# A change to a kernel

A Trainium2 kernel in raw Bass. Each change is traced through the code before it is run; then its result is given, and at the end why.

## The inputs

From the reference program:

~~~python
kernel_name = 'mk_flamingo_gated_d1_seqx_r4_7e499d'
~~~

The reference program's inputs, by name, type and shape:

~~~text
x: float32 [16, 128, 512]
ctx_2048: float32 [16, 128, 512]
g_xattn: float32 [1]
g_ffn: float32 [1]
L0_xattn_gamma: float32 []
L0_ffn_down_w: float32 [512, 256]
L0_ffn_down_b: float32 [256]
L0_ffn_up_w: float32 [256, 512]
L0_ffn_up_b: float32 [512]
L0_ffn_router_w: float32 [512, 8]
L0_ffn_router_b: float32 [8]
L0_ffn_shared_w1: float32 [256, 256]
L0_ffn_shared_b1: float32 [256]
L0_ffn_shared_w2: float32 [256, 256]
L0_ffn_shared_b2: float32 [256]
L0_ffn_core_w: float32 [512, 512]
L0_ffn_core_b: float32 [512]
L0_ffn_e0_w1: float32 [256, 256]
L0_ffn_e0_b1: float32 [256]
L0_ffn_e0_w2: float32 [256, 256]
L0_ffn_e0_b2: float32 [256]
L0_ffn_e1_w1: float32 [256, 512]
L0_ffn_e1_b1: float32 [512]
L0_ffn_e1_w2: float32 [512, 256]
L0_ffn_e1_b2: float32 [256]
L0_ffn_e2_w1: float32 [256, 768]
L0_ffn_e2_b1: float32 [768]
L0_ffn_e2_w2: float32 [768, 256]
L0_ffn_e2_b2: float32 [256]
L0_ffn_e3_w1: float32 [256, 1024]
L0_ffn_e3_b1: float32 [1024]
L0_ffn_e3_w2: float32 [1024, 256]
L0_ffn_e3_b2: float32 [256]
L0_ffn_e4_w1: float32 [256, 256]
L0_ffn_e4_b1: float32 [256]
L0_ffn_e4_w2: float32 [256, 256]
L0_ffn_e4_b2: float32 [256]
L0_ffn_e5_w1: float32 [256, 512]
L0_ffn_e5_b1: float32 [512]
L0_ffn_e5_w2: float32 [512, 256]
L0_ffn_e5_b2: float32 [256]
L0_ffn_e6_w1: float32 [256, 768]
L0_ffn_e6_b1: float32 [768]
L0_ffn_e6_w2: float32 [768, 256]
L0_ffn_e6_b2: float32 [256]
L0_ffn_e7_w1: float32 [256, 1024]
L0_ffn_e7_b1: float32 [1024]
L0_ffn_e7_w2: float32 [1024, 256]
L0_ffn_e7_b2: float32 [256]
~~~

## The kernel

This version passes the check below. Parts that the changes do not touch are left out, as marked.

~~~python
from contextlib import ExitStack
import numpy as np
import concourse.bass as bass
from concourse import mybir
F32 = mybir.dt.float32
F16 = mybir.dt.float16
U32 = mybir.dt.uint32
ALU = mybir.AluOpType
ACT = mybir.ActivationFunctionType
AX = mybir.AxisListType
P = 128
B, D, L = 16, 128, 512
NH, DH = 8, 16
QUADS = NH // 2
LB = L // P
SCALE = DH ** -0.5
EPS = 1e-5
HID = [256, 512, 768, 1024, 256, 512, 768, 1024]
E = len(HID)
LAT = 256
NT = sum(HID) // P
COST_LAMBDA = 1e-7
TILES = [h // P for h in HID] + [LAT // P]
FIRST = [sum(TILES[:e]) for e in range(E + 1)]
NTS = sum(TILES)
C_W1 = 0
C_W2 = C_W1 + NTS * LAT
C_DOWN = C_W2 + NTS * LAT
C_CORE = C_DOWN + LB * LAT
C_UP = C_CORE + LB * L
NCOL = C_UP + 2 * L
WCH = NCOL // B
R_ZERO = 127
R_MAX = 127
K_ID, K_M1, K_M2, K_ME, K_MO, K_PH, K_IOTA, K_COST, K_E = 0, 128, 256, 384, 385, 386, 388, 396, 428
NCONST = 460
class Tally:
    def __init__(self, sem, step=1):
        self.sem, self.step, self.value, self.at = sem, step, 0, {}
    def plan(self, *key, n=1):
        self.value += self.step * n
        self.at[key] = self.value
class Clock:
    def __init__(self, eng, period, setup, apart=False):
        self.eng, self.turn, self.period, self.setup = eng, None, period, setup
        self.apart = apart
    def wait(self, tally, *key, apart=False):
        if key not in tally.at:
            assert self.turn is None and key[0] < 0
            return
        v = tally.at[key]
        if self.turn is not None:
            later = (key[0] + self.period,) + key[1:]
            v = v + self.turn * (tally.at[later] - v)
            if apart or self.apart:
                v = self.eng.to_reg(v)
                self.eng.wait_ge(self.setup.sem, self.setup.value)
        self.eng.wait_ge(tally.sem, v)
    def index(self, n):
        return n if self.turn is None else n + self.turn * self.period
def pack(inputs):
    f = lambda a: np.asarray(a)
    kt = lambda w: f(w).reshape(-1, P, f(w).shape[1]).transpose(1, 0, 2)
    g = lambda n: inputs["L0_ffn_" + n]
    experts = [f"e{e}_" for e in range(E)] + ["shared_"]
    w1 = [kt(g(n + "w1")).reshape(P, 2, -1, P).transpose(0, 2, 1, 3).reshape(P, -1) for n in experts]
    w2 = [kt(g(n + "w2")).reshape(P, -1) for n in experts]
    rest = [kt(g(n)).reshape(P, -1) for n in ("down_w", "core_w", "up_w")]
    wall = np.ascontiguousarray(np.concatenate(w1 + w2 + rest, 1))
    col = lambda n: f(g(n)).reshape(-1, P).T
    bcol = np.ascontiguousarray(np.concatenate(
        [col(n + "b1") for n in experts] + [col("down_b")], 1))
    b2 = np.zeros((P, LAT), np.float32)
    for e in range(E):
        b2[e] = f(g(f"e{e}_b2"))
    b2[E] = f(g("shared_b2"))
    rw = np.zeros((P, LB, 32), np.float32)
    rw[:, :, :E] = kt(g("router_w"))
    return wall, bcol, b2, rw
def constants():
    c = np.zeros((P, NCONST), np.float32)
    c[:, K_ID:K_ID + P] = np.eye(P)
    for q in range(4):
        c[32 * q:32 * q + E, K_M1:K_M1 + E] = 1 - np.eye(E)
    c[0:E, K_M2:K_M2 + E] = 1
    c[E, K_M2 + E] = 0.1
    even = (np.arange(P) % 32) < DH
    c[:, K_ME], c[:, K_MO] = even, ~even
    c[:, K_PH] = -0.5
    c[:, K_IOTA:K_IOTA + E] = np.arange(E)
    c[:, K_COST:K_COST + 4 * E] = np.tile(np.float32(COST_LAMBDA) * np.array([2 * LAT * h for h in HID], np.float32), 4)
    c[:, K_E:K_E + 4 * E] = np.e
    return c
def program(nc, x, ctx_kv, gx, gf, gamma, wall, bcol, b2, rw, rb, upb, coreb, const, ones, out):
    att = nc.dram_tensor("att_scratch", [B, P, L], F32, kind="Internal").ap()
    sq = nc.dram_tensor("q_scratch", [B, 2, P, L], F16, kind="Internal").ap()
    sk = nc.dram_tensor("k_scratch", [B, 2, P, L], F16, kind="Internal").ap()
    sd = nc.dram_tensor("den_scratch", [B, 2, NH, L], F32, kind="Internal").ap()
    with ExitStack() as whole:
        ps = lambda n, s, c: c.enter_context(nc.psum_tensor(n, s, F32))
        sb = lambda n, s, d=F32, c=whole: c.enter_context(nc.sbuf_tensor(n, s, d))
        sem = lambda n: whole.enter_context(nc.semaphore(n))
        keep = {
            "cst": sb("cst", [P, NCONST]), "whi": sb("whi", [P, NCOL], F16), "wlo": sb("wlo", [P, NCOL], F16),
            "gate": sb("gate", [P, 6]),
            "X": sb("X", [P, G4, L]), "XA": sb("XA", [P, G4, L]), "u": sb("u", [P, G4, L]),
        }
        with ExitStack() as c:
            parts_a, ends = attention(nc, c, keep, sb, ps, sem, x, ctx_kv, gx, gf, gamma, wall, const, ones, att, sq, sk, sd)
        with ExitStack() as c:
            parts_b = ffn(nc, c, keep, sb, ps, sem, ends, x, att, bcol, b2, rw, rb, upb, coreb, out)
            block = c.enter_context(nc.Block())
            def both(name):
                def run(eng):
                    tail, rest = parts_b[name](eng)
                    parts_a[name](eng, tail)
                    rest()
                return run
            block.sync(both("sync"))
            block.tensor(both("tensor"))
            block.scalar(both("scalar"))
            block.vector(both("vector"))
            block.gpsimd(both("gpsimd"))
def attention(nc, c, keep, sb, ps, sem, x, ctx_kv, gx, gf, gamma, wall, const, ones, att, sq, sk, sd):
    cst, whi, wlo, gate = keep["cst"], keep["whi"], keep["wlo"], keep["gate"]
    ident = cst[:, K_ID:K_ID + P]
    A = lambda n, s, d=F32: sb(n, s, d, c)
    X, XA, u = keep["X"], keep["XA"], keep["u"]
    xt = [X[:, i, :] for i in range(2)]
    ct = [X[:, 2 + i, :] for i in range(2)]
    wst = [v[:, :, :].rearrange("p t q -> p (t q)")[:, 0:WCH] for v in (XA, u)]
    stacks = lambda i: [A(f"{n}{i}", [P, 2, QUADS, L], F16) for n in ("QS", "KS")] + [A(f"VT{i}", [P, LB, 2, QUADS, 32])]
    pair = [stacks(0)]
    qhl = [A(f"qhl{i}", [P, 2, L], F16) for i in range(2)]
    khl = [A(f"khl{i}", [P, 2, L], F16) for i in range(2)]
    qf, stats = A("qf", [P, L]), A("stats", [P, 6])
    pair.append(stacks(1))
    QS, KS, VT = zip(*pair)
    mx = A("mx", [P, 32])
    mrow = A("mrow", [16, P], F16)
    Pb = [A(f"P{i}", [P, L]) for i in range(8)]
    mv = [A(f"mv{i}", [P, 2]) for i in range(2)]
    ln = [A(f"ln{i}", [P, 4]) for i in range(2)]
    U = [A(f"U{g}", [P, L]) for g in range(2)]
    tn = A("tn", [P, L])
    cme = A("cme", [P, 2])
    dc, rc = A("dc", [P, NH * L // P]), A("rc", [P, NH * L // P])
    rd = A("rd", [P, L])
    ao = [A(f"ao{i}", [P, L]) for i in range(2)]
    nat = [ps(f"nat{i}", [P, 2, L], c) for i in range(2)]
    ring = [ps(f"ring{i}", [P, L], c) for i in range(3)]
    pv = ps("pv", [P, L], c)
    T = lambda n, step=1: Tally(sem(n), step)
    t_cst, t_gates, t_one, t_vt, t_gate = T("a_cst", 16), T("a_gates", 16), T("a_ones", 16), T("a_vt"), T("a_gate")
    t_set = [T(f"a_set{i}") for i in range(2)]
    t_x, t_c, t_wl = ([T(f"{n}_in{i}", 16) for i in range(2)] for n in ("x", "ctx", "w"))
    t_sq, t_sk = T("q_out", 16), T("k_out", 16)
    t_stk = [T(f"stack_in{g}", 16) for g in range(2)]
    t_m = [T(f"max_row_in{g}", 16) for g in range(2)]
    t_ds, t_dc, t_rs, t_rb = T("den_out", 16), T("den_in", 16), T("recip_out", 16), T("recip_in", 16)
    t_st = T("att_out", 16)
    t_nat, t_ring, t_pv = T("pe_nat"), T("pe_ring"), T("pe_pv")
    t_use, t_ev = T("act_ring"), T("act_evac")
    t_wh = T("act_whi")
    t_max, t_dve, t_pool = T("dve_max"), T("dve_small"), T("pool")
    t_cst.plan("all")
    STEPS, BEHIND = 8, 8
    def pe_jobs(w):
        jobs = []
        for s in range(STEPS):
            t, n = divmod(STEPS * w + s - BEHIND, STEPS)
            for half in range(2):
                if w < B:
                    jobs.append(("nat", w, 2 * s + half))
                if 0 <= t < B:
                    jobs += [("st", t, n, 2 * half), ("st", t, n, 2 * half + 1)]
            t, n = divmod(STEPS * w + s - BEHIND - 1, STEPS)
            if 0 <= t < B:
                jobs.append(("pv", t, n))
            if s == 0 and 1 <= w <= B:
                jobs.append(("m", w - 1, 1))
            if s == 1 and w < B:
                jobs += [("vt", w, 0), ("vt", w, 1)]
            if s == 5 and w < B:
                jobs.append(("m", w, 0))
        return jobs
    WINDOWS = range(B + 2)
    ring_keys = []
    for w in WINDOWS:
        for kind, *key in pe_jobs(w):
            if kind == "nat":
                t_nat.plan(*key); t_max.plan(*key)
            elif kind == "pv":
                t_pv.plan(*key)
                if key[1] % 4 == 3:
                    t_ev.plan(key[0], key[1] // 4)
            else:
                k = (key[0], kind, *key[1:])
                ring_keys.append(k)
                t_ring.plan(*k); t_use.plan(*k)
    place = {k: n for n, k in enumerate(ring_keys)}
    def dve_small(w):
        return ([(w + 1, "stats"), (w + 1, "aggr")] if w + 1 < B else []) + \
               ([(w - 2, "recip")] if w >= 2 else [])
    def pool_jobs(w):
        jobs = []
        if w + 1 < B:
            keys, queries = ("kh", "kl"), ("negm", "veps", "rstd", "rs", "qf", "qh", "ql")
            jobs += [(w + 1, n) for n in (queries + keys if w < 0 else keys + queries)]
        if w >= 2:
            jobs += [(w - 2, n) for n in ("na", "nb", "num")]
        if 0 <= w < B:
            jobs += [(w, "wlo")]
        if w >= 2:
            jobs += [(w - 2, "att")]
        return jobs
    for w in range(-1, B + 2):
        for k in dve_small(w):
            t_dve.plan(*k)
        for k in pool_jobs(w):
            t_pool.plan(*k)
        if w + 1 < B:
            for t_ in (t_x[(w + 1) % 2], t_c[(w + 1) % 2], t_sq, t_sk):
                t_.plan(w + 1)
            for g in range(2):
                t_stk[g].plan(w + 1, n=6)
        if 0 <= w < B:
            t_wl[w % 2].plan(w)
            t_wh.plan(w)
            for g in range(2):
                t_m[g].plan(w)
        if w >= 2:
            t_ds.plan(w - 2, n=2)
            t_rb.plan(w - 2)
            for t_ in (t_dc, t_rs, t_st):
                t_.plan(w - 2)
    def over_windows(eng, body, tail, apart=False):
        ck = Clock(eng, 2, t_cst, apart)
        for w in range(-1, 4):
            body(ck, w)
        with eng.Fori(0, (B - 6) // 2) as turn:
            ck.turn = turn
            body(ck, 4)
            body(ck, 5)
        ck.turn = None
        for w in range(B - 2, B + 2):
            tail.get(w, lambda: None)()
            body(ck, w)
    def sync(sp, tail):
        def stack(ck, b, g, side):
            scr, dst, parts, stored = ((sq, QS[b % 2], (0, 1, 0), t_sq), (sk, KS[b % 2], (0, 0, 1), t_sk))[side]
            ck.wait(stored, b)
            ck.wait(t_ring, b - 2, "st", 4 * g + 3, 3)
            if b < 2:
                sp.wait_ge(t_set[b].sem, 2)
            for n, part in enumerate(parts):
                src = scr[ck.index(b), part].rearrange("(j g d) q -> g d j q", g=2, d=DH)[g]
                sp.dma_start(dst[DH * n:DH * n + DH, g, :, :], src).then_inc(t_stk[g].sem, 16)
        def row_of_ones(i):
            sp.wait_ge(t_set[i].sem, 2)
            sp.dma_start(KS[i][R_MAX:R_MAX + 1, :, :, :].rearrange("o g j q -> o (g j q)"), ones).then_inc(t_one.sem, 16)
        def load_x(ck, b):
            ck.wait(t_pool, b - 2, "qf")
            sp.dma_start(xt[b % 2], x[ck.index(b)]).then_inc(t_x[b % 2].sem, 16)
        def load_ctx(ck, b):
            ck.wait(t_pool, b - 2, "kl")
            ck.wait(t_ring, b - 2, "vt", 1)
            sp.dma_start(ct[b % 2], ctx_kv[ck.index(b)]).then_inc(t_c[b % 2].sem, 16)
        def load_weights(ck, n):
            ck.wait(t_pool, n - 2, "wlo")
            sp.dma_start(wst[n % 2], wall[:, bass.ds(ck.index(n) * WCH, WCH)]).then_inc(t_wl[n % 2].sem, 16)
        def body(ck, w):
            b, t = w + 1, w - 2
            if w < 0:
                load_x(ck, 0)
                sp.dma_start(cst[:, :], const).then_inc(t_cst.sem, 16)
                load_ctx(ck, 0)
                for dst, src in ((gate[:, 0:1], gx.partition_broadcast(P)),
                                 (gate[:, 1:2], gf.partition_broadcast(P)), (gate[:, 2:3], gamma.partition_broadcast(P))):
                    sp.dma_start(dst, src).then_inc(t_gates.sem, 16)
                load_x(ck, 1)
                load_ctx(ck, 1)
                load_weights(ck, 0)
            if 0 <= w < B - 2:
                load_x(ck, w + 2)
            if 0 <= w < B - 1:
                load_weights(ck, w + 1)
            if t >= 0:
                ck.wait(t_ev, t, 1)
                for g in range(2):
                    r = DH * (1 - g)
                    sp.dma_start(sd[ck.index(t), 0].rearrange("(j g) q -> g j q", g=2)[g], U[g][r:P:32, :]).then_inc(t_ds.sem, 16)
            if 0 <= w < B - 2:
                load_ctx(ck, w + 2)
            if t >= 0:
                ck.wait(t_ds, t)
                ck.wait(t_dve, t - 1, "recip")
                sp.dma_start(dc[:, :], sd[ck.index(t), 0].rearrange("h (s q) -> (h s) q", s=P // NH)).then_inc(t_dc.sem, 16)
            if b < B:
                for side in ((0, 1) if w < 0 else (1, 0)):
                    scr, parts, t_, last = ((sq, qhl, t_sq, "ql"), (sk, khl, t_sk, "kl"))[side]
                    ck.wait(t_pool, b, last)
                    sp.dma_start(scr[ck.index(b)].rearrange("t p q -> p t q"), parts[b % 2][:, :, :]).then_inc(t_.sem, 16)
                stack(ck, b, 0, 0 if w < 0 else 1)
                stack(ck, b, 0, 1 if w < 0 else 0)
            if t >= 0:
                ck.wait(t_dve, t, "recip")
                sp.dma_start(sd[ck.index(t), 1].rearrange("h (s q) -> (h s) q", s=P // NH), rc[:, :]).then_inc(t_rs.sem, 16)
                ck.wait(t_rs, t)
                ck.wait(t_pool, t - 1, "att")
                sp.dma_start(rd[:, :], sd[ck.index(t), 1].unsqueeze(1).broadcast_to([NH, DH, L])).then_inc(t_rb.sem, 16)
                ck.wait(t_pool, t, "att")
                sp.dma_start(att[ck.index(t)], ao[t % 2][:, :]).then_inc(t_st.sem, 16)
            if b < B:
                stack(ck, b, 1, 1)
                stack(ck, b, 1, 0)
            if w < 0:
                row_of_ones(0)
                row_of_ones(1)
        over_windows(sp, body, tail, apart=True)
    def tensor(pe, tail):
        pe.wait_ge(t_cst.sem, 16)
        def ring_free(ck, key):
            n = place[key] - 3
            if n >= 0:
                ck.wait(t_use, *ring_keys[n])
        def body(ck, w):
            if w < 0:
                return
            for kind, b, *rest in pe_jobs(w):
                i = b % 2
                if kind == "nat":
                    k, = rest
                    g, j = k // 8, k % 8 // 2
                    if k % 8 == 0:
                        ck.wait(t_stk[g], b)
                    ck.wait(t_max, *((b, k - 2) if k >= 2 else (b - 1, k + 14)))
                    for h in range(2):
                        q0 = (2 * (k % 2) + h) * P
                        m = pe.matmul(nat[k % 2][:, h, :], QS[i][0:R_ZERO, g, j, q0:q0 + P], KS[i][0:R_ZERO, g, j, :],
                                      start=True, stop=True)
                    m.then_inc(t_nat.sem, 1)
                elif kind == "st":
                    s, j = rest
                    g, lb = s // 4, s % 4
                    if lb == 0 and j == 0:
                        ck.wait(t_m[g], b)
                        if b == 0 and g == 0:
                            pe.wait_ge(t_one.sem, 16 * 2)
                    key = (b, "st", s, j)
                    ring_free(ck, key)
                    pe.matmul(ring[place[key] % 3][:, :], KS[i][0:R_MAX + 1, g, j, lb * P:lb * P + P],
                              QS[i][0:R_MAX + 1, g, j, :], start=True, stop=True).then_inc(t_ring.sem, 1)
                elif kind == "pv":
                    s, = rest
                    g, lb = s // 4, s % 4
                    if s == 0:
                        ck.wait(t_use, b, "vt", 1)
                    if lb == 0:
                        ck.wait(t_ev, *((b, 0) if g else (b - 1, 1)))
                    ck.wait(t_use, b, "st", s, 3)
                    for j in range(QUADS):
                        m = pe.matmul(pv[32 * j:32 * j + 32, :], VT[i][:, lb, g, j, :], Pb[4 * (s % 2) + j][:, :],
                                      start=(lb == 0), stop=(lb == 3))
                    m.then_inc(t_pv.sem, 1)
                elif kind == "m":
                    g, = rest
                    key = (b, "m", g)
                    ck.wait(t_max, b, 8 * g + 7)
                    ring_free(ck, key)
                    pe.transpose(ring[place[key] % 3][0:16, 0:P], mx[:, 16 * g:16 * g + 16], ident).then_inc(t_ring.sem, 1)
                else:
                    a, = rest
                    key = (b, "vt", a)
                    if a == 0:
                        ck.wait(t_c[b % 2], b)
                    ring_free(ck, key)
                    for n in range(2):
                        lb = 2 * a + n
                        m = pe.transpose(ring[place[key] % 3][:, n * P:n * P + P], ct[i][:, lb * P:lb * P + P], ident)
                    m.then_inc(t_ring.sem, 1)
        over_windows(pe, body, tail)
    def scalar(act, tail):
        act.wait_ge(t_gates.sem, 16 * 3)
        act.activation(gate[:, 3:5], gate[:, 0:2], ACT.Tanh).then_inc(t_gate.sem, 1)
        act.wait_ge(t_vt.sem, 2)
        def max_row(ck, b, g):
            ck.wait(t_use, b, "m", g)
            act.dma_start(QS[b % 2][R_MAX:R_MAX + 1, g, :, :].rearrange("o j q -> o (j q)").rearrange("o (r p) -> o r p", p=P),
                          mrow[:, :]).then_inc(t_m[g].sem, 16)
        def body(ck, w):
            if w < 0:
                return
            row = None
            for kind, b, *rest in pe_jobs(w):
                i = b % 2
                if kind == "nat":
                    n, piece = rest[0] // 2 - 3, WCH // 4
                    if rest[0] % 2 == 0 and 0 <= n < 4:
                        if n == 0:
                            ck.wait(t_wl[w % 2], w)
                        m = act.copy(whi[:, bass.ds(ck.index(w) * WCH + n * piece, piece)], wst[w % 2][:, n * piece:(n + 1) * piece])
                        if n == 3:
                            m.then_inc(t_wh.sem, 1)
                    continue
                if kind == "pv":
                    s, = rest
                    if s % 4 == 3:
                        g = s // 4
                        ck.wait(t_pv, b, s)
                        ck.wait(t_pool, b - 1, "nb")
                        ck.wait(t_ds, b - 1)
                        act.copy(U[g][:, :], pv[:, :]).then_inc(t_ev.sem, 1)
                    continue
                key = (b, kind, *rest)
                bank = ring[place[key] % 3]
                ck.wait(t_ring, *key)
                if kind == "st":
                    s, j = rest
                    if j == 0:
                        ck.wait(t_pv, *((b, s - 2) if s >= 2 else (b - 1, s + 6)))
                    act.activation(Pb[4 * (s % 2) + j][:, :], bank[:, :], ACT.Exp).then_inc(t_use.sem, 1)
                    if row:
                        max_row(ck, *row)
                        row = None
                elif kind == "m":
                    g, = rest
                    if g == 1:
                        ck.wait(t_m[0], b)
                    else:
                        ck.wait(t_m[1], b - 1)
                    act.mul(mrow[:, :], bank[0:16, 0:P], -1.0).then_inc(t_use.sem, 1)
                    row = b, g
                else:
                    a, = rest
                    src = bank[:, 0:2 * P].rearrange("p (l j g d) -> p l g j d", l=2, g=2, d=DH)
                    for g in range(2):
                        m = act.copy(VT[i][:, 2 * a:2 * a + 2, g, :, DH * g:DH * g + DH], src[:, :, g, :, :])
                    m.then_inc(t_use.sem, 1)
            if row:
                max_row(ck, *row)
        over_windows(act, body, tail)
    def vector(dve, tail):
        dve.memset(KS[0][:, :, :, :], 0.0).then_inc(t_set[0].sem, 1)
        def small(ck, b, what):
            i = b % 2
            if what == "stats":
                ck.wait(t_x[b % 2], b)
                dve.bn_stats(stats[:, :], xt[i]).then_inc(t_dve.sem, 1)
            elif what == "aggr":
                ck.wait(t_dve, b, "stats", apart=True)
                dve.bn_aggr(mv[i][:, :], stats[:, :]).then_inc(t_dve.sem, 1)
            else:
                ck.wait(t_dc, b)
                ck.wait(t_rs, b - 1)
                dve.reciprocal(rc[:, :], dc[:, :]).then_inc(t_dve.sem, 1)
        def body(ck, w):
            todo = dve_small(w)
            if w < 0:
                small(ck, *todo.pop(0))
                small(ck, *todo.pop(0))
                dve.memset(QS[0][:, :, :, :], 0.0).then_inc(t_set[0].sem, 1)
            if 0 <= w < B:
                for k in range(16):
                    ck.wait(t_nat, w, k)
                    dve.tensor_reduce(mx[:, 2 * k:2 * k + 2], nat[k % 2][:, :, :], AX.X, ALU.max).then_inc(t_max.sem, 1)
                    if todo and (k in (1, 2) and todo[0][1] != "recip" or k == 9):
                        small(ck, *todo.pop(0))
            for job in todo:
                small(ck, *job)
            if w < 0:
                dve.memset(KS[1][:, :, :, :], 0.0).then_inc(t_set[1].sem, 1)
                dve.memset(QS[1][:, :, :, :], 0.0).then_inc(t_set[1].sem, 1)
        over_windows(dve, body, tail)
    def gpsimd(pool, tail):
        for i in range(2):
            pool.memset(VT[i][:, :, :, :, :], 1.0).then_inc(t_vt.sem, 1)
        pool.wait_ge(t_cst.sem, 16)
        def job(ck, b, what):
            i = b % 2
            done = lambda ins: ins.then_inc(t_pool.sem, 1)
            v, m = ln[i], mv[i]
            if what == "na":
                ck.wait(t_ev, b, 1)
                ck.wait(t_pool, b - 1, "att")
                done(pool.tensor_scalar(tn[:, :], U[0][:, :], cme[:, 0:1], 1.0, ALU.mult, ALU.mult))
            elif what == "nb":
                ck.wait(t_st, b - 2)
                done(pool.tensor_scalar(ao[i][:, :], U[1][:, :], cme[:, 1:2], 1.0, ALU.mult, ALU.mult))
            elif what == "num":
                ck.wait(t_pool, b, "nb")
                done(pool.tensor_tensor(tn[:, :], tn[:, :], ao[i][:, :], ALU.add))
            elif what == "att":
                ck.wait(t_rb, b)
                ck.wait(t_pool, b, "num")
                done(pool.tensor_tensor(ao[i][:, :], tn[:, :], rd[:, :], ALU.mult))
            elif what == "negm":
                ck.wait(t_dve, b, "aggr")
                done(pool.tensor_scalar(v[:, 0:1], m[:, 0:1], -1.0, None, ALU.mult))
            elif what == "veps":
                done(pool.tensor_scalar(v[:, 1:2], m[:, 1:2], EPS, None, ALU.add))
            elif what == "rstd":
                ck.wait(t_pool, b, "veps")
                done(pool.tensor_tensor(v[:, 2:3], v[:, 1:2], cst[:, K_PH:K_PH + 1], ALU.pow))
            elif what == "rs":
                ck.wait(t_pool, b, "rstd")
                done(pool.tensor_scalar(v[:, 3:4], v[:, 2:3], SCALE, None, ALU.mult))
            elif what == "qf":
                ck.wait(t_pool, b, "rs")
                done(pool.tensor_scalar(qf[:, :], xt[i], v[:, 0:1], v[:, 3:4], ALU.add, ALU.mult))
            elif what == "qh":
                ck.wait(t_pool, b, "qf")
                ck.wait(t_sq, b - 2)
                done(pool.tensor_scalar(qhl[i][:, 0, :], qf[:, :], 1.0, 1.0, ALU.mult, ALU.mult))
            elif what == "ql":
                ck.wait(t_pool, b, "qh")
                done(pool.tensor_tensor(qhl[i][:, 1, :], qf[:, :], qhl[i][:, 0, :], ALU.subtract))
            elif what == "kh":
                ck.wait(t_c[b % 2], b)
                ck.wait(t_sk, b - 2)
                done(pool.tensor_scalar(khl[i][:, 0, :], ct[i], 1.0, 1.0, ALU.mult, ALU.mult))
            elif what == "kl":
                ck.wait(t_pool, b, "kh")
                done(pool.tensor_tensor(khl[i][:, 1, :], ct[i], khl[i][:, 0, :], ALU.subtract))
            elif what == "wlo":
                ck.wait(t_wh, b)
                cols = bass.ds(ck.index(b) * WCH, WCH)
                done(pool.tensor_tensor(wlo[:, cols], wst[i], whi[:, cols], ALU.subtract))
        def body(ck, w):
            for k in pool_jobs(w):
                tail.get(k, lambda: None)()
                job(ck, *k)
            if w < 0:
                pool.wait_ge(t_gate.sem, 1)
                pool.tensor_tensor(gate[:, 5:6], gate[:, 3:4], gate[:, 2:3], ALU.mult).then_inc(t_gate.sem, 1)
                pool.wait_ge(t_gate.sem, 2)
                pool.tensor_scalar(cme[:, 0:2], cst[:, K_ME:K_ME + 2], gate[:, 5:6], None, ALU.mult).then_inc(t_gate.sem, 1)
                pool.wait_ge(t_gate.sem, 3)
        over_windows(pool, body, tail, apart=True)
    def free_stacks(eng):
        eng.wait_ge(t_ring.sem, t_ring.at[B - 2, "st", 7, 3])
    def free_early(eng):
        eng.wait_ge(t_ring.sem, t_ring.at[B - 2, "st", 7, 3])
        eng.wait_ge(t_pv.sem, t_pv.at[B - 2, 7])
        eng.wait_ge(t_sq.sem, t_sq.value)
        eng.wait_ge(t_sk.sem, t_sk.value)
    def free_products(eng):
        eng.wait_ge(t_pv.sem, t_pv.value)
        eng.wait_ge(t_use.sem, t_use.value)
        eng.wait_ge(t_ev.sem, t_ev.value)
    def free_hosts(eng):
        eng.wait_ge(t_pool.sem, t_pool.at[B - 1, "wlo"])
        eng.wait_ge(t_ring.sem, t_ring.at[B - 1, "vt", 1])
    def free_all(eng):
        eng.wait_ge(t_st.sem, t_st.value)
    def stored(eng, b):
        eng.wait_ge(t_st.sem, t_st.at[b,])
    def scores_read(eng):
        eng.wait_ge(t_max.sem, t_max.value)
    return ({"sync": sync, "tensor": tensor, "scalar": scalar, "vector": vector, "gpsimd": gpsimd},
            {"stacks": free_stacks, "early": free_early, "products": free_products, "hosts": free_hosts, "all": free_all,
             "stored": stored, "scores": scores_read})
ORDER = [3, 7, E, 2, 6, 1, 5, 0, 4]
SEQ = [(e, n) for e in ORDER for n in range(TILES[e])]
G4 = 4
NG = B // G4
def ffn(nc, c, keep, sb, ps, sem, ends, x, att, bcol, b2, rw, rb, upb, coreb, out):
    cst, whi, wlo, gate = keep["cst"], keep["whi"], keep["wlo"], keep["gate"]
    ident = cst[:, K_ID:K_ID + P]
    A = lambda n, s, d=F32: sb(n, s, d, c)
    X, XA, u = keep["X"], keep["XA"], keep["u"]
    uh, ul = A("uh", [P, LB, L], F16), A("ul", [P, LB, L], F16)
    bc, b2s, rws = A("bc", [P, NTS + 2]), A("b2s", [P, LAT]), A("rws", [P, LB, 32])
    rbb, tb, lp = A("rbb", [P, G4, E]), A("tb", [P, L]), A("lp", [P, L])
    gb, zs, Z = A("gb", [P, NT]), A("zs", [P, LAT]), A("Z", [P, LAT])
    st, mv, lnv = A("st4", [P, G4, 6]), A("mv4", [P, G4, 2]), A("ln4", [P, 2, G4])
    uf = A("uf", [P, LB, L])
    gbs = XA[:, :, :].rearrange("p t q -> p (t q)").bitcast(F16)
    gbh, gbl = (gbs[:, k * NT * 32:(k + 1) * NT * 32].rearrange("p (n c) -> p n c", c=32) for k in range(2))
    gf_, gh, gl = A("gf", [P, 2, L]), A("gh", [P, 2, L], F16), A("gl", [P, 2, L], F16)
    lg, pe_, pp, t8, t8i = A("lg", [P, G4, E]), A("pexp", [P, G4, E]), A("pp", [P, G4, E]), A("top", [P, G4, 8]), A("topi", [P, G4, 8], U32)
    red = A("red", [P, 8, G4])
    tif, m1, m2 = A("tif", [P, G4, 2]), A("m1", [P, G4, E]), A("m2", [P, G4, E])
    Gp, GT = A("Gp", [P, G4, P]), A("GT", [P, L])
    af = [A(f"af{i}", [P, L]) for i in range(3)]
    ah = [A(f"ah{i}", [P, L], F16) for i in range(3)]
    al = [A(f"al{i}", [P, L], F16) for i in range(3)]
    acc = A("acc", [P, G4, LAT])
    guh, gul = A("guh", [P, LB, L], F16), A("gul", [P, LB, L], F16)
    XB = A("XB", [P, G4, L])
    oh, ol = A("oh", [P, 2, L], F16), A("ol", [P, 2, L], F16)
    Y = [ps(f"Y{i}", [P, G4, LAT], c) for i in range(2)]
    H = [ps(f"H{i}", [P, L], c) for i in range(4)]
    T = lambda n, step=1: Tally(sem(n), step)
    t_in, t_xx, t_o = T("f_in", 16), T("f_x", 16), T("f_out", 16)
    t_in.plan("all", n=6)
    t_pe, t_act, t_dve, t_pool = T("f_pe"), T("f_act"), T("f_dve"), T("f_pool")
    NA = len(SEQ)
    LAG = 2
    PE_FRONT = {29: ("lg", 0), 30: ("lt", 0), 31: ("h", 0), 33: ("h", 1)}
    pe_ops = []
    for n in range(NA + LAG):
        if n < NA:
            pe_ops.append(("a", n))
        if n == 3:
            pe_ops.append(("gt", 0))
        if n >= LAG:
            pe_ops.append(("y", n - LAG))
        if 24 <= n < 24 + LB:
            pe_ops.append(("uT", n - 24))
        if n in PE_FRONT:
            pe_ops.append(PE_FRONT[n])
    pe_ops += [("core", 0), ("ot", 0), ("ot", 1), ("core", 1), ("fin", 0), ("fin", 1), ("core", 2), ("fin", 2), ("core", 3), ("fin", 3)]
    ring = [("fin", k[1]) if k[0] == "core" else k for k in pe_ops if k[0] not in ("y", "fin")]
    bank = {k: n % 4 for n, k in enumerate(ring)}
    bank["fin", G4 - 1] = 1
    ACT_EMPTIES = ("uT", "lg", "h", "a", "gt")
    def y_last(e):
        return SEQ.index((e, TILES[e] - 1))
    act_ops = []
    for n in range(NA):
        act_ops.append(("a", n))
        if n in (4, 6, 8, 10):
            act_ops.append(("gu", (n - 4) // 2))
        if n == 3:
            act_ops.append(("gt", 0))
        if 24 <= n < 24 + LB:
            act_ops.append(("uT", n - 24))
        if n in PE_FRONT and PE_FRONT[n][0] != "lt":
            act_ops.append(PE_FRONT[n])
    act_ops += [("ot", 0), ("ot", 1)]
    router = ["lred", "lb", "lmx", "lsub", "psum", "prcp", "pp"] + [f"max{t}" for t in range(G4)] + \
             [f"idx{t}" for t in range(G4)] + ["tif", "dz", "e1", "g1", "g2", "m1", "m2", "G1", "G2"]
    steps = {31: router[:4], 36: router[4:11], 37: router[11:17], 38: router[17:]}
# ... lines 635 to 672 left out
    FRONT = ("x1", "stats", "aggr", "negm", "rstd", "u", "uT", "uh", "ul", "lg", "lt", "h", "gh", "gl", "r", "pexp", "e2")
    def ahead(op):
        return int(op[0] in FRONT and op != ("r", "G"))
    def of_group(ops, r):
        if r < 0:
            late = {("pexp", 0): 1, ("gh", 0): 2, ("pexp", 1): 3, ("gh", 1): 4, ("pexp", 2): 5, ("pexp", 3): 5, ("e2", 0): 6}
            ops = sorted(ops, key=lambda op: 6 if op[0] == "r" and op[1] not in router[:4] else late.get(op, 0))
        for op in ops:
            if 0 <= r + ahead(op) < NG:
                yield (r + ahead(op), *op)
# ... lines 683 to 691 left out
    def first_front(eng, ops, do, *names):
        for k in of_group(ops, -1):
            if k[1] in (names or LATE):
                do(Clock(eng, 1, t_in), *k)
    LATE = set(FRONT) - {"x1", "stats", "aggr", "negm", "rstd", "u", "uT", "e2"}
    def over_groups(eng, ops, do, apart=False):
        ck = Clock(eng, 1, t_in, apart)
# ... lines 699 to 704 left out
        with eng.Fori(0, NG - 2) as turn:
            ck.turn = turn
            for k in of_group(ops, 1):
                do(ck, *k)
        ck.turn = None
        for k in of_group(ops, NG - 1):
            do(ck, *k)
    def sync(sp):
        def loads(ck, r):
            for t in range(G4):
                ck.wait(t_pool, r - 1, "xb", t)
            ck.wait(t_dve, r - 1, "stats", G4 - 1)
            ck.wait(t_pool, r - 1, "u", G4 - 1)
            rows = bass.ds(ck.index(r) * G4, G4)
            sp.dma_start(X[:, :, :], x[rows].rearrange("t p q -> p t q")).then_inc(t_xx.sem, 16)
            sp.dma_start(XA[:, :, :], att[rows].rearrange("t p q -> p t q")).then_inc(t_xx.sem, 16)
        def body(ck, r):
            if r + 1 < NG:
                loads(ck, r + 1)
            for t in range(G4):
                ck.wait(t_dve, r, "fin", t)
                sp.dma_start(out[ck.index(r) * G4 + t], XB[:, t, :]).then_inc(t_o.sem, 16)
        ck = Clock(sp, 1, t_in, apart=True)
        def before_16():
            ends["hosts"](sp)
            ends["stored"](sp, G4 - 1)
            loads(ck, 0)
            ends["stacks"](sp)
            for dst, src in ((bc[:, :], bcol), (b2s[:, :], b2), (rws[:, :, :], rw), (tb[:, :], upb.partition_broadcast(P)),
                             (lp[:, :], coreb.partition_broadcast(P)),
                             (rbb[:, :, :], rb.unsqueeze(0).broadcast_to([G4, E]).partition_broadcast(P))):
                sp.dma_start(dst, src).then_inc(t_in.sem, 16)
        def rest():
            sp.wait_ge(t_z.sem, 4)
            ends["all"](sp)
            body(ck, 0)
            with sp.Fori(0, NG - 2) as turn:
                ck.turn = turn
                body(ck, 1)
            ck.turn = None
            body(ck, NG - 1)
            sp.wait_ge(t_o.sem, t_o.value)
        return {B: before_16}, rest
    def tensor(pe):
        def three(dst, wc, mh, ml, first, last, swap=False, skip=False):
            for n, (a, b) in enumerate(((whi, mh), (wlo, mh), (whi, ml))):
                l, r = (b, a[:, wc]) if swap else (a[:, wc], b)
                m = pe.matmul(dst, l, r, start=first and n == 0, stop=last and n == 2, skip_group_check=skip)
            return m
        def bias_products(lo, hi):
            for n in range(lo, hi, 4):
                for k, (g_, w_, q) in enumerate((g_, w_, q) for g_, w_ in ((gbh, whi), (gbl, whi), (gbh, wlo)) for q in range(4)):
                    wc = slice(C_W2 + (n + q) * LAT, C_W2 + (n + q + 1) * LAT)
                    m = pe.matmul(Y[0][32 * q:32 * q + 32, 0, :], g_[:, n + q, :], w_[:, wc],
                                  start=(n == 0 and k < 4), stop=(n == NT - 4 and k >= 8))
            return m
        def last_user(ck, r, key):
            same = [k for k in ring if bank[k] == bank[key]]
            p, turn = same.index(key), r - ahead(key)
            before = [(turn + ahead(k), k) for k in reversed(same[:p])] + [(turn - 1 + ahead(k), k) for k in reversed(same)]
            for group, k in before:
                if 0 <= group < NG:
                    reader = t_act if k[0] in ACT_EMPTIES else t_dve
                    return ck.wait(reader, group, *(("r", "lred") if k[0] == "lt" else k))
# ... lines 769 to 896 left out
        def before_17():
            ends["early"](act)
            act.wait_ge(t_in.sem, t_in.value)
            act.activation(gb[:, :], bc[:, 0:NT], ACT.Gelu).then_inc(t_z.sem, 1)
        def rest():
            first_front(act, act_ops, do, "uT")
            act.wait_ge(t_zp.sem, 1)
            ends["products"](act)
            first_front(act, act_ops, do)
            act.wait_ge(t_z.sem, 4)
            act.copy(zs[:, :], Y[0][:, 0, :]).then_inc(t_z.sem, 1)
            act.wait_ge(t_z.sem, 6)
            act.copy(Z[:, :], Y[1][:, 0, :]).then_inc(t_z.sem, 1)
            over_groups(act, act_ops, do)
        return {B + 1: before_17}, rest
    def vector(dve):
        wide = lambda v: v.unsqueeze(2).broadcast_to([P, G4, E])
        R = lambda n: red[:, n, :]
        iota = cst[:, K_IOTA:K_IOTA + E].unsqueeze(1).broadcast_to([P, G4, E])
        def route(ck, r, what):
# ... lines 917 to 952 left out
            if what == "e1":
                ck.wait(t_pool, r, "e2", 0)
                return dve.tensor_scalar(R(5), R(4), 1.0, None, ALU.add)
            if what == "g1":
                own("e1")
# ... lines 958 to 974 left out
            return dve.tensor_tensor(Gp[:, :, 0:E], m1[:, :, :], m2[:, :, :], ALU.add)
        def do(ck, r, name, i, t=None):
            if name == "ul":
                ck.wait(t_act, r, "uT", i)
# ... lines 979 to 994 left out
            elif name == "acc":
# ... lines 996 to 1001 left out
                if o == 0:
                    ck.wait(t_pe, r - 1, "ot", 1)
                    ck.wait(t_dve, r, "r", "G")
                    m = dve.tensor_scalar(a, y, Gp[:, t, e:e + 1], None, ALU.mult)
                else:
                    ck.wait(t_dve, r, "acc", ORDER[o - 1], t)
# ... lines 1008 to 1028 left out
        def before_16():
            ends["stacks"](dve)
            first_front(dve, dve_ops, do, "stats", "aggr")
            dve.memset(gbh[:, :, :], 0.0).then_inc(t_zd.sem, 1)
            dve.memset(gbl[:, :, :], 0.0).then_inc(t_zd.sem, 1)
            dve.wait_ge(t_in.sem, t_in.value)
            dve.tensor_tensor(rbb[:, :, :], rbb[:, :, :], cst[:, K_COST:K_COST + G4 * E].rearrange("p (t e) -> p t e", t=G4),
                              ALU.subtract).then_inc(t_zd.sem, 1)
        def before_17():
            dve.wait_ge(t_zd.sem, 3)
            dve.wait_ge(t_z.sem, 1)
            for e in range(E):
                n = slice(FIRST[e], FIRST[e] + TILES[e])
                m = dve.tensor_copy(gbh[:, n, e], gb[:, n])
            m.then_inc(t_z.sem, 1)
            dve.wait_ge(t_z.sem, 2)
            for e in range(E):
                n = slice(FIRST[e], FIRST[e] + TILES[e])
                m = dve.tensor_tensor(gbl[:, n, e], gb[:, n], gbh[:, n, e], ALU.subtract)
            m.then_inc(t_z.sem, 1)
        def rest():
            ends["products"](dve)
            dve.memset(Gp[:, :, :], 0.0).then_inc(t_zd.sem, 1)
            dve.wait_ge(t_zd.sem, 4)
            dve.memset(Gp[:, :, E:E + 1], 1.0).then_inc(t_zd.sem, 1)
            dve.wait_ge(t_zd.sem, 5)
            first_front(dve, dve_ops, do)
            over_groups(dve, dve_ops, do)
        return {B: before_16, B + 1: before_17}, rest
    def gpsimd(pool):
        cast = lambda dst, src, by=1.0: pool.tensor_scalar(dst, src, by, 1.0, ALU.mult, ALU.mult)
        base = cst[:, K_E:K_E + G4 * E]
        def do(ck, r, name, i):
# ... lines 1062 to 1092 left out
            elif name == "rstd" and i == 0:
                m = pool.tensor_scalar(lnv[:, 1, :], mv[:, :, 1], EPS, None, ALU.add)
            elif name == "rstd":
                ck.wait(t_pool, r, "rstd", 0)
# ... lines 1097 to 1102 left out
        def before_att_14():
            first_front(pool, pool_ops, do, "x1", "negm", "rstd", "u")
            pool.wait_ge(t_in.sem, t_in.value)
            pool.tensor_tensor(tb[:, :], tb[:, :], lp[:, :], ALU.add).then_inc(t_zp.sem, 1)
            pool.wait_ge(t_zp.sem, 1)
            pool.tensor_scalar(tb[:, :], tb[:, :], gate[:, 4:5], 1.0, ALU.mult, ALU.mult).then_inc(t_zp.sem, 1)
        def rest():
            first_front(pool, pool_ops, do, "e2")
            over_groups(pool, pool_ops, do, apart=True)
        def before_att_15():
            pool.wait_ge(t_zp.sem, 2)
            ends["products"](pool)
            first_front(pool, pool_ops, do)
        return {(B - 2, "att"): before_att_14, (B - 1, "att"): before_att_15}, rest
    return {"sync": sync, "tensor": tensor, "scalar": scalar, "vector": vector, "gpsimd": gpsimd}
def kernel(**inputs):
# ... lines 1119 to 1129 left out
    args = {n: nc.dram_tensor(f"in_{n}", a.shape, mybir.dt.from_np(a.dtype), kind="ExternalInput").ap()
            for n, a in data.items()}
    out = nc.dram_tensor("out_0", (B, D, L), F32, kind="ExternalOutput").ap()
# ... lines 1133 to 1136 left out
~~~

## The check

Each version is built for the chip and then run in the instruction-level simulator with its race detector on. The run must end, and the outputs must be finite and agree with the reference within bounds. A version can fail by a data race, a semaphore race, a deadlock, NaN or inf, wrong values, a read of memory that it has not written, or a refusal by the build. The simulator fills memory that was never written with NaN and refuses most reads of bytes that still belong to an earlier tile.

## Change 1, to the kernel above

~~~diff
--- before.py
+++ after.py
@@ -164,7 +164,7 @@
     t_wh = T("act_whi")
     t_max, t_dve, t_pool = T("dve_max"), T("dve_small"), T("pool")
     t_cst.plan("all")
-    STEPS, BEHIND = 8, 8
+    STEPS, BEHIND = 8, 7
     def pe_jobs(w):
         jobs = []
         for s in range(STEPS):
~~~

### Trace

1. The diff has one hunk.
   - `STEPS, BEHIND = 8, 8` becomes `8, 7`. `BEHIND` is used only in `pe_jobs`, where it sets the step at which ("st", t, n, j) and ("pv", t, n) are listed.
   - Touched through that list: the order of `ring_keys` and `place` (three ring banks), the plans of `t_ring`, `t_use`, `t_pv`, `t_ev`, and the instruction order on the tensor and scalar engines. No shape, tile or name is new.

2. The new schedule, by hand. For "st", `divmod(8*w + s - 7, 8)` gives (w-1, s+1) for s = 0..6 and (w, 0) for s = 7. For "pv", `divmod(8*w + s - 8, 8)` gives (w-1, s). Before the change, all of st(w-1) lay in window w, so window 0 held no "st" at all. Now window 0 holds st(0,0,0..3) at s = 7.

3. Do the plans still build? Every st(t,n) with t in 0..15 occurs once: n = 0 in window t, n = 1..7 in window t+1. `WINDOWS` runs to 17, so all are covered; window 17 is now empty. A steady window has 32 st + 2 vt + 2 m = 36 ring jobs, and 36 % 3 = 0, so `place[key] % 3` stays constant over loop turns. Keys such as `t_ring.at[B - 2, "st", 7, 3]` and `t_pv.at[B - 2, 7]` exist. No missing key or new operand follows.

4. Is data ready for pv? pv(0,0) sits in window 1 at s = 0, after st(0,0,3) at window 0, s = 7. `ck.wait(t_use, b, "st", s, 3)` orders it, and vt(0,1) is at window 0, s = 1. This order is consistent.

5. Does the early st(0,0) get its maximum row? On the tensor engine st with lb == 0 and j == 0 does `ck.wait(t_m[g], b)`. For b = 0, g = 0, `t_m[0].plan(0)` gives 16. The only increment of `t_m[0]` is in the scalar engine's `max_row`, `.then_inc(t_m[g].sem, 16)`. Its place in that engine's stream therefore decides.

6. Scalar stream in window 0, from s = 5:
   - ("m", 0, 0): waits on `t_ring`, skips `t_m[1]` at b = -1 since that key is absent, runs `act.mul(mrow...)`, then `row = b, g`, that is (0, 0). No DMA yet.
   - s = 6: nat 12 has n = 12//2 - 3 = 3, so the last `whi` copy runs and `continue` is taken; nat 13 does nothing. The st candidate is divmod(-1, 8) = (-1, 7), which `0 <= t < B` excludes.
   - s = 7: nat 14 gives n = 4 and `continue`. Next is st(0,0,0).

7. What happens at st(0,0,0)? Scalar first executes `ck.wait(t_ring, *key)` for (0,"st",0,0). Only after that wait, and after the Exp activation, does the stream reach `if row: max_row(ck, *row)`. The flush at the end of the body, `if row: max_row(ck, *row)`, comes later still.

8. The tensor engine at the same job: `ck.wait(t_m[0], 0)` needs 16 before the matmul that carries `.then_inc(t_ring.sem, 1)`. So the scalar engine waits on the `t_ring` increment of st(0,0,0), while the tensor engine waits on `t_m[0]`, whose DMA the scalar engine has not issued. Can another `t_ring` increment let the scalar pass? Earlier ring jobs are vt(0,0), vt(0,1), m(0,0), counting 3; the key needs 4, and only the tensor engine raises `t_ring`, in that same stream. The cycle is closed.

9. Did the passing schedule escape for a reason? With 8, st(0,0,0) fell in window 1, and the end-of-body flush of window 0 issued `max_row(0, 0)` first. In a middle window now, say w = 4, s = 6 holds st(3,7,0); its activation is followed by `max_row(4, 0)` before st(4,0,0) at s = 7, so only window 0 is caught, where no previous batch exists.

10. Could another fault come earlier? Window 0 before s = 7 lists the same jobs as before: nat, vt, m and the `whi` copies, with the same waits. Pool, vector and sync keep their streams. Nothing new runs ahead of the stalled st.

11. Weighing: the circular wait between tensor (`t_m[0]` >= 16) and scalar (`t_ring` >= 4) in window 0 holds on every schedule, and the rest of the code cannot be reached past it. Left-out lines of the second part start after these streams and add no increment to `t_m[0]`, a local of `attention` that no printed `ends` entry exposes. The forecast is a hang.

Verdict before the run: it deadlocks (chance of passing: 2 in 100).

### Result

The version deadlocked.

~~~text
DeadlockException: Deadlock detected!
simulate(): machine quiescent with 23 timeline(s) still parked — deadlock:
  core 0 I-125: parked on SemWait { wait: SyncWait { sync_type: semaphore, id: 125, ant_name: Some("pe_ring"), wait_mode: sem_ge_imm, wait_value: Some(18), wait_reg: None }, receive_overhead_ns: 0 }
  core 0 I-6111: parked on SemWait { wait: SyncWait { sync_type: semaphore, id: 125, ant_name: Some("pe_ring"), wait_mode: sem_ge_imm, wait_value: Some(4), wait_reg: None }, receive_overhead_ns: 8 }
  core 0 I-800: parked on SemWait { wait: SyncWait { sync_type: semaphore, id: 117, ant_name: Some("max_row_in0"), wait_mode: sem_ge_imm, wait_value: Some(16), wait_reg: None }, receive_overhead_ns: 12 }
  core 0 I-8168: parked on SemWait { wait: SyncWait { sync_type: semaphore, id: 124, ant_name: Some("pe_nat"), wait_mode: sem_ge_imm, wait_value: Some(16), wait_reg: None }, receive_overhead_ns: 7 }
[cut]
~~~

## Trying a fix

Steps 6 to 8 found this fault: the parked wait for `max_row_in0` at 16 is the tensor engine's before st(0,0,0), and `pe_ring` at 4 is the scalar engine's for that job. A repair must issue the pending `max_row` before that `t_ring` wait.

~~~diff
--- before.py
+++ after.py
@@ -415,4 +415,7 @@
                 key = (b, kind, *rest)
                 bank = ring[place[key] % 3]
+                if row and kind == "st":
+                    max_row(ck, *row)
+                    row = None
                 ck.wait(t_ring, *key)
                 if kind == "st":
@@ -421,7 +424,4 @@
                         ck.wait(t_pv, *((b, s - 2) if s >= 2 else (b - 1, s + 6)))
                     act.activation(Pb[4 * (s % 2) + j][:, :], bank[:, :], ACT.Exp).then_inc(t_use.sem, 1)
-                    if row:
-                        max_row(ck, *row)
-                        row = None
                 elif kind == "m":
                     g, = rest
~~~

The row DMA now needs only the scalar engine's own `mul`, so `t_m[0]` reaches 16 before the scalar engine waits for st(0,0,0). Each row is still sent once, before the next `mul` into `mrow`. A steady window keeps 36 ring jobs, and the waits on `t_ev`, `t_ds` and "nb" stay ahead of their users. The remaining risk is the hand-over to the second part, whose left-out lines may rely on the old last window; that seems a modest risk. Chance of passing: 85 in 100.

The patched version passed the check.

The run confirms the cure in the simulator (the patched version was not run on a chip) and that the hand-over to the second part, doubted over left-out lines, passes. The early start of st(0,0,0) is kept. One sentence of the try claims too much: the patch issues the row DMA before the scalar engine waits for st(0,0,0), but `t_m[0]` may reach 16 while that engine is already waiting. The earlier issue is enough, since nothing in the DMA's completion depends on that wait. The new order reaches further than window 0: in every later window that has an "m" job too, the scalar engine now waits for `mul` before the next Exp.

## Why change 1 failed

The rule comes from the code: an engine must issue the DMA that enables a job before it waits, in its own stream, for that job. With `BEHIND` at 8, window 0 held no "st", and the closing `if row: max_row(ck, *row)` sent the row first. A chip would hang too, since the Trainium skill's page "Debugging Trainium Hangs" lists unsatisfiable semaphore waits as a cause; not run.

The trace in hindsight. The forecast was right, and steps 6 to 8 decided it. Step 9 holds: in later windows the st jobs of s = 6 flush the row before s = 7.

Step 11 has one false aside, "start after these streams". `return {B: before_16}` and the pool's `(B - 2, "att")` entry run second-part work inside the first part's streams, through `tail.get`. The printed entries begin only in window 16. The tensor engine's entries are left out, but `over_windows` calls none before window 14. Both are long after the stall, so the cycle stands. The part of step 11 about left-out lines rests on the printed scope of `t_m`.

The result settles the doubt of step 10: no earlier fault stops the run. The pass of the patched version shows that the moved st and pv jobs hid no second fault that the check finds.

Two statements are loose, without effect on the verdict. Step 1 lists the plans of `t_pv` and `t_ev` as touched, but the pv jobs keep their order among themselves, so those planned values do not change. Step 10 says that sync keeps its stream: its order stays, but its later `t_ring` waits for vt jobs take new values, such as 18 for vt(1,1) where 14 stood.

To carry over. When a schedule constant moves a consumer earlier, check in every window, the first included, whether the engine that defers the enabling DMA must first wait for that same consumer.
